# A change to a kernel

A Trainium2 kernel in Tile for eight cores. Each change is traced through the code before it is run; then its result is given, and at the end why.

## The inputs

From the reference program:

~~~python
kernel_name = 'mk_decoder_preln_d1_seqx_r8_08f2de'
~~~

The reference program's inputs, by name, type and shape, before any split over the cores:

~~~text
x: bfloat16 [16, 128, 256]
ctx_2048: bfloat16 [16, 128, 256]
L0_attn_wq: bfloat16 [256, 256]
L0_attn_bq: bfloat16 [256]
L0_attn_wk: bfloat16 [256, 256]
L0_attn_bk: bfloat16 [256]
L0_attn_wv: bfloat16 [256, 256]
L0_attn_bv: bfloat16 [256]
L0_attn_wo: bfloat16 [256, 256]
L0_attn_bo: bfloat16 [256]
L0_xattn_Wq: bfloat16 [128, 128]
L0_xattn_bq: bfloat16 [128]
L0_xattn_Wk: bfloat16 [128, 128]
L0_xattn_bk: bfloat16 [128]
L0_xattn_Wv: bfloat16 [128, 128]
L0_xattn_bv: bfloat16 [128]
L0_xattn_Wo: bfloat16 [128, 128]
L0_xattn_bo: bfloat16 [128]
L0_ffn_Wr: bfloat16 [32, 256]
L0_ffn_br: bfloat16 [32]
L0_ffn_W1: bfloat16 [32, 128, 256]
L0_ffn_W2: bfloat16 [32, 256, 128]
L0_ffn_Ws1: bfloat16 [256, 256]
L0_ffn_Ws2: bfloat16 [256, 256]
~~~

## The kernel

This version passes the check below.

~~~python
from contextlib import ExitStack
from concourse import mybir
from concourse.masks import make_identity
S3 = ("core_a", "core_b", "hbm")
DT = mybir.dt.bfloat16
F32 = mybir.dt.float32
I32 = mybir.dt.int32
ACT = mybir.ActivationFunctionType
OP = mybir.AluOpType
AX = mybir.AxisListType
SELF_SCALE = 1.0 / 16.0
CROSS_SCALE = 128.0 ** -0.5
GROUPS = [list(range(8))]
def input_shard_spec():
    return {
        "x": (S3, None, None),
        "ctx_2048": (S3, None, None),
        "L0_ffn_W1": (S3, None, None),
        "L0_ffn_W2": (S3, None, None),
    }
def kernel(tc, ins, outs):
    nc = tc.nc
    out = outs[0]
    V, A, G, T, SY = nc.vector, nc.scalar, nc.gpsimd, nc.tensor, nc.sync
    with ExitStack() as st:
        cp = st.enter_context(tc.sbuf_pool(name="cp", bufs=1))
        wp = st.enter_context(tc.sbuf_pool(name="wp", bufs=2))
        ps = st.enter_context(tc.psum_pool(name="ps", bufs=1))
        st.enter_context(nc.allow_low_precision(reason="bf16 operands"))
        st.enter_context(nc.allow_non_contiguous_dma(reason="bias columns"))
        def ctile(name, shape, dt=DT):
            return cp.tile(shape, dt, name=name, tag=name)
        def wtile(name, shape, dt=DT, bufs=2):
            return wp.tile(shape, dt, name=name, tag=name, bufs=bufs)
        rows = lambda n: ins[n].rearrange("(a n) -> a n", a=1)
        cols = lambda n: ins[n].rearrange("(n a) -> n a", a=1)
        sq = lambda n: ins[n].rearrange("(c p) o -> p c o", p=128)
        xs = ctile("xs", [128, 2, 256])
        cx = ctile("cx", [128, 2, 256])
        wq, wk, wv, wo = [ctile(n, [128, 2, 256]) for n in ("wq", "wk", "wv", "wo")]
        bqk = ctile("bqk", [128, 2, 2])
        brow = ctile("brow", [128, 4, 256])
        w1s = ctile("w1s", [128, 4, 256])
        w2s = ctile("w2s", [128, 4, 2, 128])
        xw = ctile("xw", [128, 4, 128])
        xb = ctile("xb", [128, 3])
        wr = ctile("wr", [32, 256])
        s1 = ctile("s1", [128, 2, 256])
        s2 = ctile("s2", [128, 2, 256])
        A.preload_act_table_set("natural_log_exp_and_others")
        V.memset(brow[:], 0.0)
        SY.dma_start(out=xs[:], in_=ins["x"].rearrange("b t d -> t b d"))
        SY.dma_start(out=wq[:], in_=sq("L0_attn_wq"))
        SY.dma_start(out=wk[:], in_=sq("L0_attn_wk"))
        SY.dma_start(out=bqk[:, 0, :], in_=ins["L0_attn_bq"].rearrange("(c p) -> p c", p=128))
        SY.dma_start(out=bqk[:, 1, :], in_=ins["L0_attn_bk"].rearrange("(c p) -> p c", p=128))
        SY.dma_start(out=wv[:], in_=sq("L0_attn_wv"))
        A.dma_start(out=w1s[:], in_=ins["L0_ffn_W1"].rearrange("e m d -> m e d"))
        A.dma_start(out=w2s[:], in_=ins["L0_ffn_W2"].rearrange("e (c p) m -> p e c m", p=128))
        SY.dma_start(out=brow[0:1, 0, :], in_=rows("L0_attn_bv"))
        SY.dma_start(out=cx[:], in_=ins["ctx_2048"].rearrange("b f s -> f b s"))
        SY.dma_start(out=xw[:, 0, :], in_=ins["L0_xattn_Wk"][:, :])
        SY.dma_start(out=xw[:, 1, :], in_=ins["L0_xattn_Wv"][:, :])
        SY.dma_start(out=xw[:, 2, :], in_=ins["L0_xattn_Wq"][:, :])
        SY.dma_start(out=xw[:, 3, :], in_=ins["L0_xattn_Wo"][:, :])
        SY.dma_start(out=wo[:], in_=sq("L0_attn_wo"))
        SY.dma_start(out=wr[:], in_=ins["L0_ffn_Wr"][:, :])
        SY.dma_start(out=s1[:], in_=ins["L0_ffn_Ws1"].rearrange("(h p) d -> p h d", p=128))
        SY.dma_start(out=s2[:], in_=sq("L0_ffn_Ws2"))
        ident = ctile("ident", [128, 128])
        make_identity(nc, ident[:])
        e0 = ctile("e0", [128, 128])
        G.memset(e0[:], 1.0)
        G.affine_select(out=e0[:], in_=e0[:], pattern=[[0, 128]], compare_op=OP.is_equal, fill=0.0, base=0, channel_multiplier=1)
        def blockmask(name, w, j):
            nb = 128 // w
            t = ctile(name + "t", [128, nb], F32)
            G.memset(t[:], 1.0)
            G.affine_select(out=t[:], in_=t[:], pattern=[[-w, nb]], compare_op=OP.is_ge, fill=0.0, base=0, channel_multiplier=1)
            G.affine_select(out=t[:], in_=t[:], pattern=[[w, nb]], compare_op=OP.is_ge, fill=0.0, base=w - 1, channel_multiplier=-1)
            r = ctile(name, [128, j], F32)
            V.tensor_reduce(out=r[:], in_=t[:].rearrange("p (i j) -> p j i", j=j), axis=AX.X, op=OP.add)
            return r
        m16 = blockmask("m16", 16, 2)
        m8 = blockmask("m8", 8, 4)
        va = [ctile(f"va{b}", [128, 16, 17]) for b in range(2)]
        G.memset(va[0][:], 1.0)
        G.dma_start(out=brow[0:1, 1, :], in_=rows("L0_attn_bo"))
        G.dma_start(out=xb[:, 0:1], in_=cols("L0_xattn_bk"))
        G.dma_start(out=brow[0:1, 2, 0:128], in_=rows("L0_xattn_bv"))
        G.dma_start(out=xb[:, 1:2], in_=cols("L0_xattn_bq"))
        G.dma_start(out=xb[:, 2:3], in_=cols("L0_xattn_bo"))
        G.dma_start(out=brow[0:1, 3, 0:32], in_=rows("L0_ffn_br"))
        G.memset(va[1][:], 1.0)
        kx = ctile("kx", [128, 2, 256])
        vx = ctile("vx", [128, 2, 2, 16, 9])
        G.memset(vx[:], 1.0)
        tie = ctile("tie", [128, 32], F32)
        G.iota(tie[:], pattern=[[1, 32]], base=0, channel_multiplier=0, allow_small_or_imprecise_dtypes=True)
        ones = ctile("ones", [128, 128])
        G.memset(ones[:], 1.0)
        eps = ctile("eps", [128, 1], F32)
        V.memset(eps[:], 1e-5)
        mhalf = ctile("mhalf", [128, 1], F32)
        V.memset(mhalf[:], -0.5)
        def bank(tag, name, dt=F32):
            return ps.tile([128, 512] if dt == F32 else [128, 1024], dt, name=name, tag=tag, bufs=2 if tag == "mm" else 1)
        def bank_sc(tag, name, dt=F32):
            return ps.tile([128, 2, 512] if dt == F32 else [128, 2, 1024], dt, name=name, tag="sc", bufs=2)[:, 0, :]
        def layernorm(src, name, pool=False):
            s6 = wtile("s6", [128, 6], F32, 4)
            V.bn_stats(out=s6[:], in_=src)
            mv = wtile("mv", [128, 2], F32, 4)
            V.bn_aggr(out=mv[:], in_=s6[:])
            rs = wtile("rs", [128, 1], F32, 4)
            if pool:
                ve = wtile("ve", [128, 1], F32, 4)
                G.tensor_tensor(out=ve[:], in0=mv[:, 1:2], in1=eps[:], op=OP.add)
                G.tensor_tensor(out=rs[:], in0=ve[:], in1=mhalf[:], op=OP.pow)
            else:
                ve = wtile("ve", [128, 1], F32, 4)
                A.activation(ve[:], mv[:, 1:2], ACT.Ln, bias=eps[:])
                A.activation(rs[:], ve[:], ACT.Exp, scale=-0.5)
            xn = wtile(name, [128, 256])
            V.tensor_scalar(out=xn[:], in0=src, scalar1=mv[:, 0:1], scalar2=rs[:], op0=OP.subtract, op1=OP.mult)
            return xn
        def transpose2(xn, name, tag, bank=bank):
            p = bank(tag, "p_" + name, DT)
            for c in range(2):
                T.transpose(p[:, c * 128:(c + 1) * 128], xn[:, c * 128:(c + 1) * 128], ident[:])
            xT = wtile(name, [128, 2, 128])
            V.tensor_copy(xT[:].rearrange("p a b -> p (a b)"), p[:, 0:256])
            return xT
        x1 = [ctile(f"x1_{b}", [128, 256], F32) for b in range(2)]
        x2 = [ctile(f"x2_{b}", [128, 256], F32) for b in range(2)]
        rall = ctile("rall", [128, 96], F32)
        def safe_probs(s, n, w, scale, pt):
            mx = wtile("fmx", [128, n], F32)
            V.tensor_reduce(out=mx[:], in_=s, axis=AX.X, op=OP.max)
            V.tensor_scalar(out=mx[:], in0=mx[:], scalar1=-scale, scalar2=None, op0=OP.mult)
            pn = wtile("fpn", [128, 512])
            for i in range(n):
                A.activation(pn[:, i * w:(i + 1) * w], s[:, i, :], ACT.Exp, bias=mx[:, i:i + 1], scale=scale)
            m = n * w // 128
            pp = bank("mm", "fpp", DT)
            for i in range(m):
                T.transpose(pp[:, i * 128:(i + 1) * 128], pn[:, i * 128:(i + 1) * 128], ident[:])
            V.tensor_copy(pt, pp[:, 0:m * 128])
        def self_attn(b, tag, safe=False):
            xn = layernorm(xs[:, b, :], "xn1")
            xT = transpose2(xn, "x1T", "mm")
            pq = []
            for n, w in (("p_q", wq), ("p_k", wk)):
                p = bank("mm", n)
                pq.append(p)
                for c in range(2):
                    for d in range(2):
                        T.matmul(p[:, c * 128:(c + 1) * 128], w[:, d, c * 128:(c + 1) * 128], xT[:, d, :], start=d == 0, stop=d == 1)
            kT = wtile("kT", [128, 2, 128])
            qb = wtile("qb", [128, 2, 2, 128])
            for c in range(2):
                V.scalar_tensor_tensor(out=qb[:, c], in0=pq[0][:, c * 128:(c + 1) * 128].unsqueeze(1).broadcast_to([128, 2, 128]), scalar=bqk[:, 0, c:c + 1], in1=m16[:].unsqueeze(2).broadcast_to([128, 2, 128]), op0=OP.add, op1=OP.mult)
                A.activation(kT[:, c, :], pq[1][:, c * 128:(c + 1) * 128], ACT.Identity, bias=bqk[:, 1, c:c + 1])
            pv = bank(tag, "p_v")
            for d in range(2):
                T.matmul(pv[:, 0:256], xT[:, d, :], wv[:, d, :], start=d == 0, stop=False)
            T.matmul(pv[:, 0:256], e0[:], brow[:, 0, :], start=False, stop=True)
            V.tensor_copy(va[b][:, :, 0:16], pv[:, 0:256].rearrange("p (h e) -> p h e", h=16))
            po = bank(tag, "po")
            if safe:
                for c in range(2):
                    for i in range(4):
                        s = bank("mm", "fs")
                        for j in range(2):
                            T.matmul(s[:, j * 128:(j + 1) * 128], qb[32 * i:32 * i + 32, c, j, :], kT[32 * i:32 * i + 32, c, :], start=True, stop=True)
                        pt = wtile("fpt", [128, 4, 128])
                        safe_probs(s[:, 0:256].rearrange("p (j k) -> p j k", j=2), 2, 128, SELF_SCALE, pt[:, 0:2, :].rearrange("p j q -> p (j q)"))
                        for j in range(2):
                            h = c * 8 + i * 2 + j
                            T.matmul(po[:, h * 17:h * 17 + 17], pt[:, j, :], va[b][:, h, :], start=True, stop=True)
            else:
                for ip in range(2):
                    s = ps.tile([128, 2, 512], F32, name="s", tag="sc", bufs=2)
                    for c in range(2):
                        for i2 in range(2):
                            i = ip * 2 + i2
                            T.matmul(s[:, i2, c * 256:(c + 1) * 256], kT[32 * i:32 * i + 32, c, :], qb[32 * i:32 * i + 32, c, :, :].rearrange("p j q -> p (j q)"), start=True, stop=True)
                    pt = wtile("pt", [128, 2, 2, 2, 128], bufs=3)
                    A.activation(pt[:].rearrange("p i c j q -> p (i c j q)"), s[:].rearrange("p i f -> p (i f)"), ACT.Exp, scale=SELF_SCALE)
                    for i2 in range(2):
                        for c in range(2):
                            for j in range(2):
                                h = c * 8 + (ip * 2 + i2) * 2 + j
                                T.matmul(po[:, h * 17:h * 17 + 17], pt[:, i2, c, j, :], va[b][:, h, :], start=True, stop=True)
            pov = po[:, 0:272].rearrange("p (h e) -> p h e", h=16)
            ri = rall[:, b * 16:(b + 1) * 16]
            V.reciprocal(ri, pov[:, :, 16])
            on = wtile("on", [128, 256])
            V.tensor_tensor(out=on[:].rearrange("p (h e) -> p h e", h=16), in0=pov[:, :, 0:16], in1=ri.unsqueeze(2).broadcast_to([128, 16, 16]), op=OP.mult)
            oT = transpose2(on, "oT", tag)
            pw = bank(tag, "p_wo")
            for c in range(2):
                T.matmul(pw[:, 0:256], oT[:, c, :], wo[:, c, :], start=c == 0, stop=False)
            T.matmul(pw[:, 0:256], e0[:], brow[:, 1, :], start=False, stop=True)
            V.tensor_tensor(out=x1[b][:], in0=pw[:, 0:256], in1=xs[:, b, :], op=OP.add)
        xwT = ctile("xwT", [128, 4, 128])
        def xkv():
            p = bank("mm", "p_xw", DT)
            for i in range(4):
                T.transpose(p[:, i * 128:(i + 1) * 128], xw[:, i, :], ident[:])
            V.tensor_copy(xwT[:].rearrange("p a b -> p (a b)"), p[:, 0:512])
            p = bank("mm", "p_kx")
            T.matmul(p[:], xwT[:, 0, :], cx[:].rearrange("p b s -> p (b s)"), start=True, stop=True)
            V.tensor_scalar(out=kx[:].rearrange("p b s -> p (b s)"), in0=p[:], scalar1=xb[:, 0:1], scalar2=None, op0=OP.add)
            p = bank("mm", "p_vx")
            for b in range(2):
                for kc in range(2):
                    o = (b * 2 + kc) * 128
                    T.matmul(p[:, o:o + 128], cx[:, b, kc * 128:(kc + 1) * 128], xwT[:, 1, :], start=True, stop=False)
                    T.matmul(p[:, o:o + 128], e0[:], brow[:, 2, 0:128], start=False, stop=True)
            A.copy(vx[:].rearrange("p b k h e -> p (b k h) e")[:, :, 0:8], p[:].rearrange("p (g e) -> p g e", e=8))
        def cross_head(b):
            xn = layernorm(x1[b][:], "xn2", pool=True)
            p = bank("mm", "p_xq")
            T.matmul(p[:, 0:256], xwT[:, 2, :], xn[:], start=True, stop=True)
            qb = wtile("xqb", [128, 4, 256])
            for j in range(0, 4, 2):
                V.scalar_tensor_tensor(out=qb[:, j:j + 2, :], in0=p[:, 0:256].unsqueeze(1).broadcast_to([128, 2, 256]), scalar=xb[:, 1:2], in1=m8[:, j:j + 2].unsqueeze(2).broadcast_to([128, 2, 256]), op0=OP.add, op1=OP.mult)
            return qb
        def cross_attn(b, qb, tag, safe=False):
            po = bank(tag, "pox")
            pov = po[:, 0:288].rearrange("p (c h e) -> p c h e", c=2, h=16)
            if safe:
                for j in range(4):
                    for i in range(4):
                        h = i * 4 + j
                        s = bank("mm", "fs")
                        for qc in range(2):
                            T.matmul(s[:, qc * 256:(qc + 1) * 256], qb[32 * i:32 * i + 32, j, qc * 128:(qc + 1) * 128], kx[32 * i:32 * i + 32, b, :], start=True, stop=True)
                        pt = wtile("fpt", [128, 4, 128])
                        safe_probs(s[:].rearrange("p (c k) -> p c k", c=2), 2, 256, CROSS_SCALE, pt[:].rearrange("p a q -> p (a q)"))
                        for qc in range(2):
                            for kc in range(2):
                                T.matmul(pov[:, qc, h, :], pt[:, qc * 2 + kc, :], vx[:, b, kc, h, :], start=kc == 0, stop=kc == 1)
            else:
                for j in range(4):
                    for ip in range(2):
                        s = ps.tile([128, 2, 512], F32, name="s", tag="sc", bufs=2)
                        for kc in range(2):
                            for i2 in range(2):
                                i = ip * 2 + i2
                                T.matmul(s[:, i2, kc * 256:(kc + 1) * 256], kx[32 * i:32 * i + 32, b, kc * 128:(kc + 1) * 128], qb[32 * i:32 * i + 32, j, :], start=True, stop=True)
                        pt = wtile("pt", [128, 2, 2, 2, 128], bufs=3)
                        A.activation(pt[:].rearrange("p i k c q -> p (i k c q)"), s[:].rearrange("p i f -> p (i f)"), ACT.Exp, scale=CROSS_SCALE)
                        for i2 in range(2):
                            h = (ip * 2 + i2) * 4 + j
                            for qc in range(2):
                                for kc in range(2):
                                    T.matmul(pov[:, qc, h, :], pt[:, i2, kc, qc, :], vx[:, b, kc, h, :], start=kc == 0, stop=kc == 1)
            ri = rall[:, 32 + b * 32:64 + b * 32]
            V.reciprocal(ri.rearrange("p (c h) -> p c h", c=2), pov[:, :, :, 8])
            on = wtile("onx", [128, 32, 8])
            V.tensor_tensor(out=on[:], in0=po[:, 0:288].rearrange("p (g e) -> p g e", e=9)[:, :, 0:8], in1=ri.unsqueeze(2).broadcast_to([128, 32, 8]), op=OP.mult)
            oT = transpose2(on[:].rearrange("p g e -> p (g e)"), "oTx", tag)
            pw = bank(tag, "p_xo")
            T.matmul(pw[:, 0:256], xwT[:, 3, :], oT[:].rearrange("p c q -> p (c q)"), start=True, stop=True)
            V.scalar_tensor_tensor(out=x2[b][:], in0=pw[:, 0:256], scalar=xb[:, 2:3], in1=x1[b][:], op0=OP.add, op1=OP.add)
        w1o = ctile("w1o", [128, 1024])
        w2o = ctile("w2o", [128, 1024])
        w1a = ctile("w1a", [128, 8, 1024])
        w2a = ctile("w2a", [128, 8, 1024])
        wrT = ctile("wrT", [128, 2, 32])
        s1T = ctile("s1T", [128, 2, 2, 128])
        s2T = ctile("s2T", [128, 2, 256])
        def gather(src, dst, every):
            p = bank_sc("", "p_w", DT)
            for i in range(8):
                T.transpose(p[:, i * 128:(i + 1) * 128], src[:, i * 128:(i + 1) * 128], ident[:])
            for i in range(0, 1024, 512):
                (A.copy if src is w2f else V.tensor_copy)(dst[:, i:i + 512], p[:, i:i + 512])
            with tc.collective(replica_groups=GROUPS, shared_outs=[every[:]], sems=1) as cc:
                cc.remote_dma_broadcast_einops(every[:], dst[:], remote_sem=cc.sems[0], repeat="R p f -> S p R f")
                cc.wait_inc(cc.sems[0], 16, acquire=[every[:]])
        def ffn_weights():
            p = bank("mm", "p_wr", DT)
            for c in range(2):
                T.transpose(p[:, c * 32:(c + 1) * 32], wr[:, c * 128:(c + 1) * 128], ident[0:32, 0:32])
            V.tensor_copy(wrT[:].rearrange("p a b -> p (a b)"), p[:, 0:64])
            p = bank("mm", "p_ws", DT)
            for h in range(2):
                for c in range(2):
                    o = (h * 2 + c) * 128
                    T.transpose(p[:, o:o + 128], s1[:, h, c * 128:(c + 1) * 128], ident[:])
                    T.transpose(p[:, 512 + o:512 + o + 128], s2[:, c, h * 128:(h + 1) * 128], ident[:])
            V.tensor_copy(s1T[:].rearrange("p a b c -> p (a b c)"), p[:, 0:512])
            V.tensor_copy(s2T[:].rearrange("p a b -> p (a b)"), p[:, 512:1024])
            V.tensor_scalar(out=tie[:], in0=tie[:], scalar1=-(2.0 ** -22), scalar2=1.0, op0=OP.mult, op1=OP.add)
        ys = [ctile(f"ys{b}", [128, 256]) for b in range(2)]
        ev = [ctile(f"ev{b}", [128, 8, 256]) for b in range(2)]
        def moe_head(b, bank):
            xn = layernorm(x2[b][:], "xn3", pool=b == 0)
            xT = transpose2(xn, "x3T", "mm", bank)
            pl = bank("mm", "p_l")
            for c in range(2):
                T.matmul(pl[:, 0:32], xT[:, c, :], wrT[:, c, :], start=c == 0, stop=False)
            T.matmul(pl[:, 0:32], e0[:], brow[:, 3, 0:32], start=False, stop=True)
            ez = wtile("ez", [128, 32], F32)
            A.activation(ez[:], pl[:, 0:32], ACT.Exp, scale=-1.0)
            V.tensor_scalar(out=ez[:], in0=ez[:], scalar1=1.0, scalar2=None, op0=OP.add)
            sg = wtile("sg", [128, 32], F32)
            V.reciprocal(sg[:], ez[:])
            key = wtile("key", [128, 8, 4], F32)
            V.tensor_tensor(out=key[:].rearrange("p g f -> p (g f)"), in0=sg[:], in1=tie[:], op=OP.mult)
            pr = key[:].rearrange("p g (a b) -> p g a b", b=2)
            mx = wtile("mx", [128, 8, 2], F32)
            sm = wtile("sm", [128, 8, 2], F32)
            V.tensor_tensor(out=mx[:], in0=pr[:, :, :, 0], in1=pr[:, :, :, 1], op=OP.max)
            V.tensor_tensor(out=sm[:], in0=pr[:, :, :, 0], in1=pr[:, :, :, 1], op=OP.add)
            t1 = wtile("t1", [128, 8], F32)
            t2 = wtile("t2", [128, 8], F32)
            V.tensor_tensor(out=t1[:], in0=mx[:, :, 0], in1=mx[:, :, 1], op=OP.add)
            V.tensor_tensor(out=t2[:], in0=sm[:, :, 0], in1=sm[:, :, 1], op=OP.max)
            gw = wtile("gw", [128, 8], F32)
            V.tensor_tensor(out=gw[:], in0=t1[:], in1=t2[:], op=OP.max)
            g8 = wtile("g8", [128, 8], F32)
            V.max(g8[:], gw[:])
            mk = wtile("mk", [128, 32], F32)
            V.scalar_tensor_tensor(out=mk[:].rearrange("p (g f) -> p g f", f=4), in0=gw[:].unsqueeze(2).broadcast_to([128, 8, 4]), scalar=g8[:, 3:4], in1=key[:], op0=OP.is_ge, op1=OP.mult)
            e8 = wtile("e8", [128, 8], F32)
            V.max(e8[:], mk[:])
            gs = wtile("gs", [128, 32], F32)
            sw = wtile("sw", [128, 1], F32)
            V.scalar_tensor_tensor(out=gs[:], in0=mk[:], scalar=e8[:, 5:6], in1=sg[:], op0=OP.is_ge, op1=OP.mult, accum_out=sw[:])
            V.tensor_scalar(out=sw[:], in0=sw[:], scalar1=1e-20, scalar2=0.4, op0=OP.add, op1=OP.mult)
            V.reciprocal(sw[:], sw[:])
            gq = wtile("gq", [128, 4, 32])
            V.tensor_scalar(out=gq[:], in0=gs[:].unsqueeze(1).broadcast_to([128, 4, 32]), scalar1=sw[:], scalar2=None, op0=OP.mult)
            return xT, gq
        def gate_rows(gq, bank):
            pgt = bank("mm", "p_gt", DT)
            T.transpose(pgt[:, 0:128], gq[:].rearrange("p r e -> p (r e)"), ident[:])
            gT = wtile("gT", [128, 128])
            V.tensor_copy(gT[:], pgt[:, 0:128])
            return gT
        def gate_bank(gT, pg, g):
            r0 = 32 * (g % 4)
            for e in range(4):
                ee = g * 4 + e
                T.matmul(pg[:, e * 128:(e + 1) * 128], ident[r0:r0 + 32, r0 + ee:r0 + ee + 1].broadcast_to([32, 128]), gT[r0:r0 + 32, :], start=True, stop=True)
        def gate_spread(gT):
            gb = wtile("gb", [128, 32, 128])
            for g in range(0, 8, 2):
                pg = [bank("mm", "p_g") for _ in range(2)]
                for i in range(2):
                    gate_bank(gT, pg[i], g + i)
                for i in range(2):
                    A.copy(gb[:, (g + i) * 4:(g + i) * 4 + 4, :].rearrange("p a b -> p (a b)"), pg[i][:])
            return gb
        def moe_hidden(b, xT):
            sqa = wtile("sqa", [128, 34, 128])
            ph = bank("mm", "p_sh")
            for h in range(2):
                for c in range(2):
                    T.matmul(ph[:, h * 128:(h + 1) * 128], s1T[:, h, c, :], xT[:, c, :], start=c == 0, stop=c == 1)
            r = wtile("r", [128, 512], bufs=4)
            V.tensor_scalar(out=r[:, 0:256], in0=ph[:, 0:256], scalar1=0.0, scalar2=None, op0=OP.max)
            V.tensor_tensor(out=sqa[:, 32:34, :].rearrange("p a b -> p (a b)"), in0=r[:, 0:256], in1=r[:, 0:256], op=OP.mult)
            def hidden(ph, g):
                for e in range(4):
                    for c in range(2):
                        T.matmul(ph[:, e * 128:(e + 1) * 128], w1a[:, g, (e * 2 + c) * 128:(e * 2 + c + 1) * 128], xT[:, c, :], start=c == 0, stop=c == 1)
            def square(g, r):
                dst = sqa[:, g * 4:g * 4 + 4, :].rearrange("p a b -> p (a b)")
                (G if b == 0 or g % 3 == 0 else V).tensor_tensor(out=dst, in0=r, in1=r, op=OP.mult)
            if b == 0:
                for g in range(8):
                    ph = bank("mm", "p_h")
                    hidden(ph, g)
                    r = wtile("r", [128, 512], bufs=4)
                    if g % 2 == 0:
                        V.tensor_scalar(out=r[:], in0=ph[:], scalar1=0.0, scalar2=None, op0=OP.max)
                    else:
                        A.activation(r[:], ph[:], ACT.Relu)
                    square(g, r[:])
            else:
                for g in range(0, 8, 2):
                    ph = ps.tile([128, 2, 512], F32, name="ph", tag="sc", bufs=2)
                    r = wtile("r2", [128, 2, 512], bufs=2)
                    for i in range(2):
                        hidden(ph[:, i, :], g + i)
                    A.activation(r[:].rearrange("p i f -> p (i f)"), ph[:].rearrange("p i f -> p (i f)"), ACT.Relu)
                    for i in range(2):
                        square(g + i, r[:, i, :])
            return sqa
        def moe_out(b, sqa, tag, gT=None, gb=None):
            py = bank(tag, "py")
            for h in range(2):
                T.matmul(py[:, 0:256], sqa[:, 32 + h, :], s2T[:, h, :], start=h == 0, stop=False)
            for gp in range(0, 8, 2):
                if gb is None:
                    pg = [bank("mm", "p_g") for _ in range(2)]
                    for i in range(2):
                        gate_bank(gT, pg[i], gp + i)
                for i in range(2):
                    g = gp + i
                    a = wtile("a", [128, 512], bufs=4)
                    flat = lambda t: t[:, g * 4:g * 4 + 4, :].rearrange("p a b -> p (a b)")
                    V.tensor_tensor(out=a[:], in0=flat(sqa), in1=pg[i][:] if gb is None else flat(gb), op=OP.mult)
                    for e in range(4):
                        T.matmul(py[:, 0:256], a[:, e * 128:(e + 1) * 128], w2a[:, g, e * 256:(e + 1) * 256], start=False, stop=g == 7 and e == 3)
            V.tensor_tensor(out=ys[b][:], in0=py[:, 0:256], in1=x2[b][:], op=OP.add)
        def send(b):
            with tc.collective(replica_groups=GROUPS, shared_outs=[ev[b][:]], sems=1) as cc:
                cc.remote_dma_broadcast_einops(ev[b][:], ys[b][:], remote_sem=cc.sems[0], repeat="R p f -> S p R f")
                cc.wait_inc(cc.sems[0], 16, acquire=[ev[b][:]])
            SY.dma_start(out=out.rearrange("(r b) t d -> b t r d", b=2)[b], in_=ev[b][:])
        fl = ctile("fl", [128, 1])
        fls = ctile("fls", [128, 4], F32)
        fle = ctile("fle", [128, 8, 4], F32)
        fli = ctile("fli", [128, 1], I32)
        def flag():
            ok = wtile("ok", [128, 96], F32)
            ok2 = wtile("ok2", [128, 96], F32)
            cnt = wtile("cnt", [128, 1], F32)
            V.tensor_scalar(out=ok[:], in0=rall[:], scalar1=1e-30, scalar2=None, op0=OP.is_ge)
            V.scalar_tensor_tensor(out=ok2[:], in0=rall[:], scalar=1e30, in1=ok[:], op0=OP.is_le, op1=OP.mult, accum_out=cnt[:])
            V.tensor_scalar(out=fl[:], in0=cnt[:], scalar1=-1.0, scalar2=96.0, op0=OP.mult, op1=OP.add)
            p = bank_sc("", "p_f")
            T.matmul(p[:, 0:1], ones[:], fl[:], start=True, stop=True)
            V.tensor_copy(fls[:], p[:, 0:1].broadcast_to([128, 4]))
            with tc.collective(replica_groups=GROUPS, shared_outs=[fle[:]], sems=1) as cc:
                cc.remote_dma_broadcast_einops(fle[:], fls[:], remote_sem=cc.sems[0], repeat="R p f -> S p R f")
                cc.wait_inc(cc.sems[0], 16, acquire=[fle[:]])
            tot = wtile("tot", [128, 1], F32)
            V.tensor_reduce(out=tot[:], in_=fle[:, :, 0], axis=AX.X, op=OP.add)
            V.tensor_copy(fli[:], tot[:])
        self_attn(0, "o")
        self_attn(1, "y")
        xkv()
        w1f, w2f = w1s[:].rearrange("p e d -> p (e d)"), w2s[:].rearrange("p e c m -> p (e c m)")
        gather(w1f, w1o, w1a)
        q0 = cross_head(0)
        gather(w2f, w2o, w2a)
        q1 = cross_head(1)
        cross_attn(0, q0, "o")
        ffn_weights()
        xT0, gq0 = moe_head(0, bank)
        cross_attn(1, q1, "y")
        h0 = moe_hidden(0, xT0)
        xT1, gq1 = moe_head(1, bank_sc)
        gb0 = gate_spread(gate_rows(gq0, bank))
        moe_out(0, h0, "o", gb=gb0)
        send(0)
        h1 = moe_hidden(1, xT1)
        gb1 = gate_spread(gate_rows(gq1, bank))
        flag()
        moe_out(1, h1, "y", gb=gb1)
        send(1)
        bad = nc.values_load(fli[0:1, 0:1], min_val=0, max_val=8 * 128 * 96)
        with tc.If(bad != 0):
            for b in range(2):
                self_attn(b, "o", safe=True)
                cross_attn(b, cross_head(b), "o", safe=True)
                xT, gq = moe_head(b, bank)
                moe_out(b, moe_hidden(b, xT), "y", gT=gate_rows(gq, bank))
                send(b)
~~~

## The check

Each version is built for the chip and then run in the instruction-level simulator with its race detector on. The run must end, and the outputs must be finite and agree with the reference within bounds. A version can fail by a data race, a semaphore race, a deadlock, NaN or inf, wrong values, a read of memory that it has not written, or a refusal by the build. The simulator fills memory that was never written with NaN and refuses most reads of bytes that still belong to an earlier tile. Tile gives a tile its slot at its first write; tiles of one tag take their slots in the order in which the code first writes them, while other ready work may be reordered; a deadlock over slots is found when the kernel is built.

## Change 1, to the kernel above

~~~diff
--- before.py
+++ after.py
@@ -62,8 +62,8 @@
         SY.dma_start(out=xw[:, 0, :], in_=ins["L0_xattn_Wk"][:, :])
         SY.dma_start(out=xw[:, 1, :], in_=ins["L0_xattn_Wv"][:, :])
         SY.dma_start(out=xw[:, 2, :], in_=ins["L0_xattn_Wq"][:, :])
+        SY.dma_start(out=wo[:], in_=sq("L0_attn_wo"))
         SY.dma_start(out=xw[:, 3, :], in_=ins["L0_xattn_Wo"][:, :])
-        SY.dma_start(out=wo[:], in_=sq("L0_attn_wo"))
         SY.dma_start(out=wr[:], in_=ins["L0_ffn_Wr"][:, :])
         SY.dma_start(out=s1[:], in_=ins["L0_ffn_Ws1"].rearrange("(h p) d -> p h d", p=128))
         SY.dma_start(out=s2[:], in_=sq("L0_ffn_Ws2"))
@@ -146,9 +146,9 @@
             for i in range(m):
                 T.transpose(pp[:, i * 128:(i + 1) * 128], pn[:, i * 128:(i + 1) * 128], ident[:])
             V.tensor_copy(pt, pp[:, 0:m * 128])
-        def self_attn(b, tag, safe=False):
+        def self_head(b, tag):
             xn = layernorm(xs[:, b, :], "xn1")
-            xT = transpose2(xn, "x1T", "mm")
+            xT = transpose2(xn, "x1T", tag)
             pq = []
             for n, w in (("p_q", wq), ("p_k", wk)):
                 p = bank("mm", n)
@@ -160,12 +160,18 @@
             qb = wtile("qb", [128, 2, 2, 128])
             for c in range(2):
                 V.scalar_tensor_tensor(out=qb[:, c], in0=pq[0][:, c * 128:(c + 1) * 128].unsqueeze(1).broadcast_to([128, 2, 128]), scalar=bqk[:, 0, c:c + 1], in1=m16[:].unsqueeze(2).broadcast_to([128, 2, 128]), op0=OP.add, op1=OP.mult)
-                A.activation(kT[:, c, :], pq[1][:, c * 128:(c + 1) * 128], ACT.Identity, bias=bqk[:, 1, c:c + 1])
+                if b == 0:
+                    A.activation(kT[:, c, :], pq[1][:, c * 128:(c + 1) * 128], ACT.Identity, bias=bqk[:, 1, c:c + 1])
+                else:
+                    V.tensor_scalar(out=kT[:, c, :], in0=pq[1][:, c * 128:(c + 1) * 128], scalar1=bqk[:, 1, c:c + 1], scalar2=None, op0=OP.add)
             pv = bank(tag, "p_v")
             for d in range(2):
                 T.matmul(pv[:, 0:256], xT[:, d, :], wv[:, d, :], start=d == 0, stop=False)
             T.matmul(pv[:, 0:256], e0[:], brow[:, 0, :], start=False, stop=True)
             V.tensor_copy(va[b][:, :, 0:16], pv[:, 0:256].rearrange("p (h e) -> p h e", h=16))
+            return qb, kT
+        def self_units(b, tag, qk, safe=False):
+            qb, kT = qk
             po = bank(tag, "po")
             if safe:
                 for c in range(2):
@@ -178,20 +184,22 @@
                         for j in range(2):
                             h = c * 8 + i * 2 + j
                             T.matmul(po[:, h * 17:h * 17 + 17], pt[:, j, :], va[b][:, h, :], start=True, stop=True)
-            else:
-                for ip in range(2):
-                    s = ps.tile([128, 2, 512], F32, name="s", tag="sc", bufs=2)
+                return po
+            for ip in range(2):
+                s = ps.tile([128, 2, 512], F32, name="s", tag="sc", bufs=2)
+                for c in range(2):
+                    for i2 in range(2):
+                        i = ip * 2 + i2
+                        T.matmul(s[:, i2, c * 256:(c + 1) * 256], kT[32 * i:32 * i + 32, c, :], qb[32 * i:32 * i + 32, c, :, :].rearrange("p j q -> p (j q)"), start=True, stop=True)
+                pt = wtile("pt", [128, 2, 2, 2, 128], bufs=3)
+                A.activation(pt[:].rearrange("p i c j q -> p (i c j q)"), s[:].rearrange("p i f -> p (i f)"), ACT.Exp, scale=SELF_SCALE)
+                for i2 in range(2):
                     for c in range(2):
-                        for i2 in range(2):
-                            i = ip * 2 + i2
-                            T.matmul(s[:, i2, c * 256:(c + 1) * 256], kT[32 * i:32 * i + 32, c, :], qb[32 * i:32 * i + 32, c, :, :].rearrange("p j q -> p (j q)"), start=True, stop=True)
-                    pt = wtile("pt", [128, 2, 2, 2, 128], bufs=3)
-                    A.activation(pt[:].rearrange("p i c j q -> p (i c j q)"), s[:].rearrange("p i f -> p (i f)"), ACT.Exp, scale=SELF_SCALE)
-                    for i2 in range(2):
-                        for c in range(2):
-                            for j in range(2):
-                                h = c * 8 + (ip * 2 + i2) * 2 + j
-                                T.matmul(po[:, h * 17:h * 17 + 17], pt[:, i2, c, j, :], va[b][:, h, :], start=True, stop=True)
+                        for j in range(2):
+                            h = c * 8 + (ip * 2 + i2) * 2 + j
+                            T.matmul(po[:, h * 17:h * 17 + 17], pt[:, i2, c, j, :], va[b][:, h, :], start=True, stop=True)
+            return po
+        def self_tail(b, tag, po):
             pov = po[:, 0:272].rearrange("p (h e) -> p h e", h=16)
             ri = rall[:, b * 16:(b + 1) * 16]
             V.reciprocal(ri, pov[:, :, 16])
@@ -199,9 +207,9 @@
             V.tensor_tensor(out=on[:].rearrange("p (h e) -> p h e", h=16), in0=pov[:, :, 0:16], in1=ri.unsqueeze(2).broadcast_to([128, 16, 16]), op=OP.mult)
             oT = transpose2(on, "oT", tag)
             pw = bank(tag, "p_wo")
+            T.matmul(pw[:, 0:256], e0[:], brow[:, 1, :], start=True, stop=False)
             for c in range(2):
-                T.matmul(pw[:, 0:256], oT[:, c, :], wo[:, c, :], start=c == 0, stop=False)
-            T.matmul(pw[:, 0:256], e0[:], brow[:, 1, :], start=False, stop=True)
+                T.matmul(pw[:, 0:256], oT[:, c, :], wo[:, c, :], start=False, stop=c == 1)
             V.tensor_tensor(out=x1[b][:], in0=pw[:, 0:256], in1=xs[:, b, :], op=OP.add)
         xwT = ctile("xwT", [128, 4, 128])
         def xkv():
@@ -211,7 +219,7 @@
             V.tensor_copy(xwT[:].rearrange("p a b -> p (a b)"), p[:, 0:512])
             p = bank("mm", "p_kx")
             T.matmul(p[:], xwT[:, 0, :], cx[:].rearrange("p b s -> p (b s)"), start=True, stop=True)
-            V.tensor_scalar(out=kx[:].rearrange("p b s -> p (b s)"), in0=p[:], scalar1=xb[:, 0:1], scalar2=None, op0=OP.add)
+            A.activation(kx[:].rearrange("p b s -> p (b s)"), p[:], ACT.Identity, bias=xb[:, 0:1])
             p = bank("mm", "p_vx")
             for b in range(2):
                 for kc in range(2):
@@ -224,10 +232,10 @@
             p = bank("mm", "p_xq")
             T.matmul(p[:, 0:256], xwT[:, 2, :], xn[:], start=True, stop=True)
             qb = wtile("xqb", [128, 4, 256])
-            for j in range(0, 4, 2):
-                V.scalar_tensor_tensor(out=qb[:, j:j + 2, :], in0=p[:, 0:256].unsqueeze(1).broadcast_to([128, 2, 256]), scalar=xb[:, 1:2], in1=m8[:, j:j + 2].unsqueeze(2).broadcast_to([128, 2, 256]), op0=OP.add, op1=OP.mult)
+            for j, n in ((0, 1), (1, 1), (2, 2)):
+                V.scalar_tensor_tensor(out=qb[:, j:j + n, :], in0=p[:, 0:256].unsqueeze(1).broadcast_to([128, n, 256]), scalar=xb[:, 1:2], in1=m8[:, j:j + n].unsqueeze(2).broadcast_to([128, n, 256]), op0=OP.add, op1=OP.mult)
             return qb
-        def cross_attn(b, qb, tag, safe=False):
+        def cross_units(b, qb, tag, safe=False):
             po = bank(tag, "pox")
             pov = po[:, 0:288].rearrange("p (c h e) -> p c h e", c=2, h=16)
             if safe:
@@ -242,26 +250,29 @@
                         for qc in range(2):
                             for kc in range(2):
                                 T.matmul(pov[:, qc, h, :], pt[:, qc * 2 + kc, :], vx[:, b, kc, h, :], start=kc == 0, stop=kc == 1)
-            else:
-                for j in range(4):
-                    for ip in range(2):
-                        s = ps.tile([128, 2, 512], F32, name="s", tag="sc", bufs=2)
-                        for kc in range(2):
-                            for i2 in range(2):
-                                i = ip * 2 + i2
-                                T.matmul(s[:, i2, kc * 256:(kc + 1) * 256], kx[32 * i:32 * i + 32, b, kc * 128:(kc + 1) * 128], qb[32 * i:32 * i + 32, j, :], start=True, stop=True)
-                        pt = wtile("pt", [128, 2, 2, 2, 128], bufs=3)
-                        A.activation(pt[:].rearrange("p i k c q -> p (i k c q)"), s[:].rearrange("p i f -> p (i f)"), ACT.Exp, scale=CROSS_SCALE)
+                return po
+            for j in range(4):
+                for ip in range(2):
+                    s = ps.tile([128, 2, 512], F32, name="s", tag="sc", bufs=2)
+                    for kc in range(2):
                         for i2 in range(2):
-                            h = (ip * 2 + i2) * 4 + j
-                            for qc in range(2):
-                                for kc in range(2):
-                                    T.matmul(pov[:, qc, h, :], pt[:, i2, kc, qc, :], vx[:, b, kc, h, :], start=kc == 0, stop=kc == 1)
+                            i = ip * 2 + i2
+                            T.matmul(s[:, i2, kc * 256:(kc + 1) * 256], kx[32 * i:32 * i + 32, b, kc * 128:(kc + 1) * 128], qb[32 * i:32 * i + 32, j, :], start=True, stop=True)
+                    pt = wtile("pt", [128, 2, 2, 2, 128], bufs=3)
+                    A.activation(pt[:].rearrange("p i k c q -> p (i k c q)"), s[:].rearrange("p i f -> p (i f)"), ACT.Exp, scale=CROSS_SCALE)
+                    for i2 in range(2):
+                        h = (ip * 2 + i2) * 4 + j
+                        for qc in range(2):
+                            for kc in range(2):
+                                T.matmul(pov[:, qc, h, :], pt[:, i2, kc, qc, :], vx[:, b, kc, h, :], start=kc == 0, stop=kc == 1)
+            return po
+        def cross_norm(b, tag, po):
             ri = rall[:, 32 + b * 32:64 + b * 32]
-            V.reciprocal(ri.rearrange("p (c h) -> p c h", c=2), pov[:, :, :, 8])
+            V.reciprocal(ri.rearrange("p (c h) -> p c h", c=2), po[:, 0:288].rearrange("p (c h e) -> p c h e", c=2, h=16)[:, :, :, 8])
             on = wtile("onx", [128, 32, 8])
             V.tensor_tensor(out=on[:], in0=po[:, 0:288].rearrange("p (g e) -> p g e", e=9)[:, :, 0:8], in1=ri.unsqueeze(2).broadcast_to([128, 32, 8]), op=OP.mult)
-            oT = transpose2(on[:].rearrange("p g e -> p (g e)"), "oTx", tag)
+            return transpose2(on[:].rearrange("p g e -> p (g e)"), "oTx", tag)
+        def cross_out(b, tag, oT):
             pw = bank(tag, "p_xo")
             T.matmul(pw[:, 0:256], xwT[:, 3, :], oT[:].rearrange("p c q -> p (c q)"), start=True, stop=True)
             V.scalar_tensor_tensor(out=x2[b][:], in0=pw[:, 0:256], scalar=xb[:, 2:3], in1=x1[b][:], op0=OP.add, op1=OP.add)
@@ -336,79 +347,69 @@
             gq = wtile("gq", [128, 4, 32])
             V.tensor_scalar(out=gq[:], in0=gs[:].unsqueeze(1).broadcast_to([128, 4, 32]), scalar1=sw[:], scalar2=None, op0=OP.mult)
             return xT, gq
-        def gate_rows(gq, bank):
-            pgt = bank("mm", "p_gt", DT)
-            T.transpose(pgt[:, 0:128], gq[:].rearrange("p r e -> p (r e)"), ident[:])
-            gT = wtile("gT", [128, 128])
-            V.tensor_copy(gT[:], pgt[:, 0:128])
-            return gT
-        def gate_bank(gT, pg, g):
-            r0 = 32 * (g % 4)
-            for e in range(4):
-                ee = g * 4 + e
-                T.matmul(pg[:, e * 128:(e + 1) * 128], ident[r0:r0 + 32, r0 + ee:r0 + ee + 1].broadcast_to([32, 128]), gT[r0:r0 + 32, :], start=True, stop=True)
-        def gate_spread(gT):
-            gb = wtile("gb", [128, 32, 128])
-            for g in range(0, 8, 2):
-                pg = [bank("mm", "p_g") for _ in range(2)]
-                for i in range(2):
-                    gate_bank(gT, pg[i], g + i)
-                for i in range(2):
-                    A.copy(gb[:, (g + i) * 4:(g + i) * 4 + 4, :].rearrange("p a b -> p (a b)"), pg[i][:])
-            return gb
-        def moe_hidden(b, xT):
-            sqa = wtile("sqa", [128, 34, 128])
-            ph = bank("mm", "p_sh")
-            for h in range(2):
-                for c in range(2):
-                    T.matmul(ph[:, h * 128:(h + 1) * 128], s1T[:, h, c, :], xT[:, c, :], start=c == 0, stop=c == 1)
-            r = wtile("r", [128, 512], bufs=4)
-            V.tensor_scalar(out=r[:, 0:256], in0=ph[:, 0:256], scalar1=0.0, scalar2=None, op0=OP.max)
-            V.tensor_tensor(out=sqa[:, 32:34, :].rearrange("p a b -> p (a b)"), in0=r[:, 0:256], in1=r[:, 0:256], op=OP.mult)
-            def hidden(ph, g):
+        flat4 = lambda t, g: t[:, g * 4:g * 4 + 4, :].rearrange("p a b -> p (a b)")
+        class Moe:
+            def __init__(self, b, xT, gq, tag):
+                self.b, self.xT, self.gq, self.tag = b, xT, gq, tag
+                self.sqa = wtile("sqa", [128, 34, 128])
+                self.gb = wtile("gb", [128, 32, 128])
+            def shared(self):
+                ph = bank("mm", "p_sh")
+                for h in range(2):
+                    for c in range(2):
+                        T.matmul(ph[:, h * 128:(h + 1) * 128], s1T[:, h, c, :], self.xT[:, c, :], start=c == 0, stop=c == 1)
+                r = wtile("rs_h", [128, 256])
+                V.tensor_scalar(out=r[:], in0=ph[:, 0:256], scalar1=0.0, scalar2=None, op0=OP.max)
+                V.tensor_tensor(out=self.sqa[:, 32:34, :].rearrange("p a b -> p (a b)"), in0=r[:], in1=r[:], op=OP.mult)
+            def hidden(self, g, ph, relu, square):
                 for e in range(4):
                     for c in range(2):
-                        T.matmul(ph[:, e * 128:(e + 1) * 128], w1a[:, g, (e * 2 + c) * 128:(e * 2 + c + 1) * 128], xT[:, c, :], start=c == 0, stop=c == 1)
-            def square(g, r):
-                dst = sqa[:, g * 4:g * 4 + 4, :].rearrange("p a b -> p (a b)")
-                (G if b == 0 or g % 3 == 0 else V).tensor_tensor(out=dst, in0=r, in1=r, op=OP.mult)
-            if b == 0:
-                for g in range(8):
-                    ph = bank("mm", "p_h")
-                    hidden(ph, g)
-                    r = wtile("r", [128, 512], bufs=4)
-                    if g % 2 == 0:
-                        V.tensor_scalar(out=r[:], in0=ph[:], scalar1=0.0, scalar2=None, op0=OP.max)
-                    else:
-                        A.activation(r[:], ph[:], ACT.Relu)
-                    square(g, r[:])
-            else:
-                for g in range(0, 8, 2):
-                    ph = ps.tile([128, 2, 512], F32, name="ph", tag="sc", bufs=2)
-                    r = wtile("r2", [128, 2, 512], bufs=2)
+                        T.matmul(ph[:, e * 128:(e + 1) * 128], w1a[:, g, (e * 2 + c) * 128:(e * 2 + c + 1) * 128], self.xT[:, c, :], start=c == 0, stop=c == 1)
+                r = wtile("r", [128, 512], bufs=4)
+                if relu is A:
+                    A.activation(r[:], ph, ACT.Relu)
+                else:
+                    V.tensor_scalar(out=r[:], in0=ph, scalar1=0.0, scalar2=None, op0=OP.max)
+                square.tensor_tensor(out=flat4(self.sqa, g), in0=r[:], in1=r[:], op=OP.mult)
+            def gates(self):
+                pgt = bank("mm", "p_gt", DT)
+                T.transpose(pgt[:, 0:128], self.gq[:].rearrange("p r e -> p (r e)"), ident[:])
+                self.gT = wtile("gT", [128, 128])
+                V.tensor_copy(self.gT[:], pgt[:, 0:128])
+            def spread(self, g):
+                pg = [bank("mm", "p_g") for _ in range(2)]
+                for e in range(4):
                     for i in range(2):
-                        hidden(ph[:, i, :], g + i)
-                    A.activation(r[:].rearrange("p i f -> p (i f)"), ph[:].rearrange("p i f -> p (i f)"), ACT.Relu)
-                    for i in range(2):
-                        square(g + i, r[:, i, :])
-            return sqa
-        def moe_out(b, sqa, tag, gT=None, gb=None):
-            py = bank(tag, "py")
-            for h in range(2):
-                T.matmul(py[:, 0:256], sqa[:, 32 + h, :], s2T[:, h, :], start=h == 0, stop=False)
-            for gp in range(0, 8, 2):
-                if gb is None:
-                    pg = [bank("mm", "p_g") for _ in range(2)]
-                    for i in range(2):
-                        gate_bank(gT, pg[i], gp + i)
+                        r0, ee = 32 * ((g + i) % 4), (g + i) * 4 + e
+                        T.matmul(pg[i][:, e * 128:(e + 1) * 128], ident[r0:r0 + 32, r0 + ee:r0 + ee + 1].broadcast_to([32, 128]), self.gT[r0:r0 + 32, :], start=True, stop=True)
                 for i in range(2):
-                    g = gp + i
-                    a = wtile("a", [128, 512], bufs=4)
-                    flat = lambda t: t[:, g * 4:g * 4 + 4, :].rearrange("p a b -> p (a b)")
-                    V.tensor_tensor(out=a[:], in0=flat(sqa), in1=pg[i][:] if gb is None else flat(gb), op=OP.mult)
-                    for e in range(4):
-                        T.matmul(py[:, 0:256], a[:, e * 128:(e + 1) * 128], w2a[:, g, e * 256:(e + 1) * 256], start=False, stop=g == 7 and e == 3)
-            V.tensor_tensor(out=ys[b][:], in0=py[:, 0:256], in1=x2[b][:], op=OP.add)
+                    A.copy(flat4(self.gb, g + i), pg[i][:])
+                for i in range(2):
+                    a = wtile("a", [128, 512], bufs=8)
+                    V.tensor_tensor(out=a[:], in0=flat4(self.sqa, g + i), in1=flat4(self.gb, g + i), op=OP.mult)
+                    self.a[g + i] = a
+            a = None
+            def out_shared(self):
+                self.a = {}
+                self.py = bank(self.tag, "py")
+                for h in range(2):
+                    T.matmul(self.py[:, 0:256], self.sqa[:, 32 + h, :], s2T[:, h, :], start=h == 0, stop=False)
+            def out(self, g):
+                for e in range(4):
+                    T.matmul(self.py[:, 0:256], self.a[g][:, e * 128:(e + 1) * 128], w2a[:, g, e * 256:(e + 1) * 256], start=False, stop=g == 7 and e == 3)
+            def finish(self):
+                V.tensor_tensor(out=ys[self.b][:], in0=self.py[:, 0:256], in1=x2[self.b][:], op=OP.add)
+        def moe_all(m):
+            m.shared()
+            for g in range(8):
+                m.hidden(g, bank("mm", "p_h")[:], A, G)
+            m.gates()
+            m.out_shared()
+            for g in range(0, 8, 2):
+                m.spread(g)
+                m.out(g)
+                m.out(g + 1)
+            m.finish()
         def send(b):
             with tc.collective(replica_groups=GROUPS, shared_outs=[ev[b][:]], sems=1) as cc:
                 cc.remote_dma_broadcast_einops(ev[b][:], ys[b][:], remote_sem=cc.sems[0], repeat="R p f -> S p R f")
@@ -434,33 +435,81 @@
             tot = wtile("tot", [128, 1], F32)
             V.tensor_reduce(out=tot[:], in_=fle[:, :, 0], axis=AX.X, op=OP.add)
             V.tensor_copy(fli[:], tot[:])
-        self_attn(0, "o")
-        self_attn(1, "y")
+        w1f, w2f = w1s[:].rearrange("p e d -> p (e d)"), w2s[:].rearrange("p e c m -> p (e c m)")
+        qk0 = self_head(0, "o")
+        qk1 = self_head(1, "y")
+        po0 = self_units(0, "o", qk0)
+        po1 = self_units(1, "y", qk1)
+        self_tail(0, "o", po0)
         xkv()
-        w1f, w2f = w1s[:].rearrange("p e d -> p (e d)"), w2s[:].rearrange("p e c m -> p (e c m)")
+        q0 = cross_head(0)
+        self_tail(1, "y", po1)
+        q1 = cross_head(1)
         gather(w1f, w1o, w1a)
-        q0 = cross_head(0)
         gather(w2f, w2o, w2a)
-        q1 = cross_head(1)
-        cross_attn(0, q0, "o")
+        po0 = cross_units(0, q0, "o")
+        cross_out(0, "o", cross_norm(0, "o", po0))
+        xT0, gq0 = moe_head(0, bank)
         ffn_weights()
-        xT0, gq0 = moe_head(0, bank)
-        cross_attn(1, q1, "y")
-        h0 = moe_hidden(0, xT0)
-        xT1, gq1 = moe_head(1, bank_sc)
-        gb0 = gate_spread(gate_rows(gq0, bank))
-        moe_out(0, h0, "o", gb=gb0)
-        send(0)
-        h1 = moe_hidden(1, xT1)
-        gb1 = gate_spread(gate_rows(gq1, bank))
-        flag()
-        moe_out(1, h1, "y", gb=gb1)
+        po1 = cross_units(1, q1, "y")
+        m0 = Moe(0, xT0, gq0, "o")
+        with tc.manual_schedule(engines={mybir.EngineType.PE}):
+            m0.shared()
+            for g in range(4):
+                m0.hidden(g, bank("mm", "p_h")[:], (V, A)[g % 2], (G, G, V, G)[g])
+            oT1 = cross_norm(1, "y", po1)
+            for g in range(4, 6):
+                m0.hidden(g, bank("mm", "p_h")[:], (V, A)[g % 2], (V, G)[g % 2])
+            cross_out(1, "y", oT1)
+            for g in range(6, 8):
+                m0.hidden(g, bank("mm", "p_h")[:], (V, A)[g % 2], (G, V)[g % 2])
+            m0.gates()
+            m0.out_shared()
+            m0.spread(0)
+            xT1, gq1 = moe_head(1, bank_sc)
+            m1 = Moe(1, xT1, gq1, "y")
+            def hid1(g):
+                ph = ps.tile([128, 2, 512], F32, name="ph", tag="sc", bufs=2)
+                m1.hidden(g, ph[:, 0, :], A, V)
+                m1.hidden(g + 1, ph[:, 1, :], (A, V)[g // 2 % 2], G)
+            m0.spread(2)
+            m0.out(0)
+            m0.out(1)
+            hid1(0)
+            m0.spread(4)
+            m0.out(2)
+            m0.out(3)
+            hid1(2)
+            m0.spread(6)
+            m0.out(4)
+            m0.out(5)
+            hid1(4)
+            m0.out(6)
+            m0.out(7)
+            m0.finish()
+            send(0)
+            m1.shared()
+            hid1(6)
+            m1.gates()
+            m1.out_shared()
+            m1.spread(0)
+            flag()
+            m1.spread(2)
+            m1.out(0)
+            m1.out(1)
+            m1.spread(4)
+            m1.out(2)
+            m1.out(3)
+            m1.spread(6)
+            for g in range(4, 8):
+                m1.out(g)
+            m1.finish()
         send(1)
         bad = nc.values_load(fli[0:1, 0:1], min_val=0, max_val=8 * 128 * 96)
         with tc.If(bad != 0):
             for b in range(2):
-                self_attn(b, "o", safe=True)
-                cross_attn(b, cross_head(b), "o", safe=True)
+                self_tail(b, "o", self_units(b, "o", self_head(b, "o"), safe=True))
+                cross_out(b, "o", cross_norm(b, "o", cross_units(b, cross_head(b), "o", safe=True)))
                 xT, gq = moe_head(b, bank)
-                moe_out(b, moe_hidden(b, xT), "y", gT=gate_rows(gq, bank))
+                moe_all(Moe(b, xT, gq, "y"))
                 send(b)
~~~

### Trace

Step 1. The hunks, in order.
- Loads: `wo` is queued on SY ahead of `xw[:, 3, :]`.
- `self_attn` becomes `self_head`, `self_units` and `self_tail`. The x1T transpose moves from PSUM tag "mm" to `tag` ("o" or "y"). For b == 1, kT is made by VectorE. The bias matmul goes first on `pw`.
- `xkv`: kx is evacuated by ScalarE.
- `cross_head`: mask multiplies over j ranges 0:1, 1:2 and 2:4.
- `cross_attn` becomes `cross_units`, `cross_norm` and `cross_out`.
- The MoE functions become class `Moe` (tags sqa, gb, rs_h, r, gT, a with bufs=8) and `moe_all`. Tag r2 goes.
- Main sequence: heads and units interleaved, gathers after both cross heads, `moe_head(0, bank)` above `ffn_weights()`, then a PE manual schedule over both MoE halves.
- The fallback branch calls the new functions.

Step 2. Loads. `wo` and `xw` are separate tiles, each written once, and their readers (`self_tail` and the transposes of `xkv`) come later in the code. The swap of two SY lines alters arrival time only.

Step 3. PSUM budget and tag order. "mm" has 2 banks, "o" 1, "y" 1, and "sc" 2 slots of 2 banks: 8 in all, as before. On tag "o" the first writes run p_x1T, p_v, po, p_oT, p_wo. Does any of these need a later one to finish first? p_x1T ends with the copy to xT. p_v needs xT, and ends with the copy into `va[0]`. po ends with `V.reciprocal` and the normalising multiply. p_oT ends with its copy, and `pw` follows. Each release depends only on earlier work. "y" runs the same chain for b = 1. The wtiles kT, qb and x1T have two buffers each, for b = 0 and b = 1, so holding `qk0` and `qk1` together fits.

Step 4. The `pw` group. `T.matmul(pw[:, 0:256], e0[:], brow[:, 1, :], start=True, stop=False)` clears the bits, then c = 0 and c = 1 accumulate with `stop=c == 1`. The same three products are summed, and `brow` row 1 was filled by a GpSimd DMA after the memset of the whole tile. No other group is open in that bank.

Step 5. New operands. `V.tensor_scalar` for kT reads PSUM once and a bf16 [128,1] scalar; the Trainium skill's VectorE page says such a scalar may be read at its own dtype. `A.activation(kx..., p[:], ACT.Identity, bias=xb[:, 0:1])` reads one full bank, adds the same bias as before, and covers all 512 columns. In `cross_head`, (0,1), (1,1), (2,2) cover j = 0, 1, 2 and 3 exactly once.

Step 6. `cross_units`, `cross_norm`, `cross_out`. `po` is 288 columns, and the reciprocal's view rebuilds the same `(c h e)` shape locally. The later `pw` of tag "o" follows p_oTx. For b = 0 the sequence ends with `x2[0]` written before `moe_head(0, bank)` is traced, so `layernorm(x2[b][:], ...)` has its source.

Step 7. Remaining operands of `moe_head(0, bank)`. The printed order after the change is:
`cross_out(0, "o", cross_norm(0, "o", po0))`
`xT0, gq0 = moe_head(0, bank)`
`ffn_weights()`
Within `moe_head`, c = 0 runs `T.matmul(pl[:, 0:32], xT[:, c, :], wrT[:, c, :], start=c == 0, stop=False)`, and c = 1 the same with `wrT[:, 1, :]`. Who writes `wrT` before this? It is allocated by `ctile("wrT", [128, 2, 32])` with no memset and no DMA. The load fills `wr`, a different tile of 32 partitions. The only writer is `V.tensor_copy(wrT[:].rearrange("p a b -> p (a b)"), p[:, 0:64])`, which stands inside `ffn_weights()`. In the earlier order that call preceded `moe_head(0, bank)`; now it follows.

Step 8. Could scheduling put the copy first anyway? Dependencies come from the access history in trace order. When the matmul is traced, `wrT` has no writer, so there is no read-after-write edge. The copy traced afterwards is a write after a read, so it must wait for the matmul. The edge therefore points the wrong way on every schedule. Since a tile takes its slot at its first write, `wrT` has no slot yet when the matmul reads it; in any case those bytes hold no written data. This does not close.

Step 9. A second operand of the same move. `tie` is written by iota as 0..31, and `ffn_weights()` turns it in place into 1 − n·2^-22. The line `V.tensor_tensor(out=key..., in0=sg[:], in1=tie[:], op=OP.mult)` in `moe_head(0)` now reads the raw 0..31, so expert 0 gets key 0 and high-numbered experts win. This would route tokens to wrong experts with finite values. It lies downstream of the wrT matmul in the same function.

Step 10. Do other readers of the `ffn_weights` outputs stay behind it? `s1T` is read in `m0.shared()` and `s2T` in `m0.out_shared()`, both after the call. `moe_head(1, bank_sc)` also comes after it. Only b = 0's router is affected.

Step 11. The `Moe` class. `self.a` becomes a dict in `out_shared`, called before the first `spread` in both halves and in `moe_all`. `self.gT` comes from `gates`, also earlier. At g = 0 `spread` writes pg[0] from row group 0 and pg[1] from row group 32; at g = 2 from 64 and 96; at g = 6 likewise 64 and 96. Each bank receives matmuls from one row tile only, so the row-tile collision warned of in the Trainium skill's PSUM page does not arise. `finish` follows `out(7)`, whose e = 3 carries the stop.

Step 12. Slots under the fixed PE order. Tag "a" has 8 buffers; m0 holds at most four at once (spread(2) before out(0), out(1)), and m1 at most four. "mm" is taken in turn by p_sh, p_h, p_gt and p_g, each evacuated by ScalarE or VectorE with no need of later PE work. p_x3T and p_l of head 1 use "sc", then `ph` uses "sc", and p_f follows hid1(6). py of m0 takes "o" after p_xo of b = 0, and py of m1 takes "y" after p_xo of b = 1. No cycle shows. How `send(0)` and `flag()` interact with the manual schedule inside the builder is not printed.

Step 13. Space. Tag a grows by 4 KiB per partition, r2's 4 KiB goes, and rs_h adds 1 KiB; growth is small.

Step 14. Weighing. The raw `tie` would give wrong routing, but the `wrT` read comes first and is certain: every order places the router matmul of batch 0 ahead of the only write of `wrT`. Unwritten bytes would be NaN in the simulator, yet the read itself is the earlier event. The forecast is a failure by a read of memory that was never written, with a build refusal on that same read as the lesser possibility.

Verdict before the run: it reads memory that it has not written, or goes out of bounds (chance of passing: 3 in 100).

### Result

The version read memory that it had not written, or went out of bounds.

~~~text
concourse.bass_interp.WorkerFailure: Worker process crashed during simulation: 1 (exit code 1), 2 (exit code 1), 3 (exit code 1), 4 (exit code 1), 5 (exit code 1), 6 (exit code 1), 7 (exit code 1), 8 (exit code 1)
Worker 1 raised RuntimeError: Attempt to read data for sbuf tensor wrT_189 (id: 45) accessed memory that's uninitialized
(The other workers' errors are in this exception's `raised`, and on stderr.)
~~~

## Trying a fix

Step 7 found this. `wrT_189` in the message is the `wrT` tile that `moe_head(0, bank)` multiplies before `ffn_weights()` fills it. Restoring the call order supplies the copy first, and also scales `tie` before its use, the second slip, found in step 9.

~~~diff
--- before.py
+++ after.py
@@ -450,6 +450,6 @@
         po0 = cross_units(0, q0, "o")
         cross_out(0, "o", cross_norm(0, "o", po0))
+        ffn_weights()
         xT0, gq0 = moe_head(0, bank)
-        ffn_weights()
         po1 = cross_units(1, q1, "y")
         m0 = Moe(0, xT0, gq0, "o")
~~~

With the call first, the router matmul and the multiply by `tie` each wait for their writer. `p_wr` and `p_ws` take tag "mm" and are released by VectorE copies, so no slot cycle arises, and no space is added. The main remaining risk is a fault that the first one hid, above all in the PE manual schedule around `send(0)` and `flag()`. The rest of the change keeps its operands and sums, which favours a pass. Chance of passing: 85 in 100.

The patched version passed the check.

The pass confirms that restoring the call order cures the fault, and it shows no second fault behind the first; it says nothing certain of a chip, where the patched version was not run. It moves the whole call, so the `p_ws` bank, whose results `s1T` and `s2T` `moe_head(0, bank)` does not read, also comes before that head's tiles in the order of tag "mm"; the readers of `wrT` and `tie` need only the `wrT` copy and the scaling of `tie` first. It gives up only the placing of `ffn_weights()` after `moe_head(0, bank)`. By the code, another place in the main sequence above `moe_head(0, bank)`, such as just before the line that calls `cross_out`, would also put both writers first.

## Why change 1 failed

Dependencies follow the order in which the code issues accesses, as step 8 states: a reader issued before its only writer gets no producer to wait for. What protected `wrT` and `tie` before the change was only that `ffn_weights()` stood above `moe_head(0, bank)`.

A chip would be harmed: its matmul would multiply by whatever bytes lay there, and `tie` would still hold 0 to 31, so tokens of batch 0 would be routed wrongly (not run).

The trace in hindsight. The forecast was right, and for the real cause: steps 7 and 8 hold. Step 9's second fault, the raw `tie`, is real in the code, was masked by the earlier stop, and is gone from the patched version.

Step 11's row groups hold on a recount: 32 * (2 % 4) = 64 and 32 * (6 % 4) = 64. Step 2 is loose in "each written once": four loads fill `xw`, one slice each, but no slice is written twice, so its conclusion stands.

Step 12's finding of no slot cycle, and its doubt about `send(0)` and `flag()` under the manual schedule, rested partly on unprinted builder code; the patched version keeps those lines and settles them for build and simulator.

To carry over. When a call that prepares constant tiles is moved among calls that read them, list every tile it writes, in-place updates included, and confirm that each reader that needs the prepared value still follows the call in the code.
